# A change to a kernel

A Trainium2 kernel in raw Bass. Each change is traced through the code before it is run; then its result is given, and at the end why.

## The inputs

From the reference program:

~~~python
kernel_name = 'mk_flamingo_gated_d1_seqx_r4_462b58'
~~~

The reference program's inputs, by name, type and shape:

~~~text
x: float32 [16, 128, 512]
ctx_512: float32 [16, 128, 128]
g_xattn: float32 [1]
g_ffn: float32 [1]
L0_xattn_q_norm_w: float32 [512]
L0_xattn_k_norm_w: float32 [128]
L0_xattn_w_out: float32 [512, 512]
L0_ffn_W0: float32 [2048, 512]
L0_ffn_bias0: float32 [2048]
L0_ffn_W1: float32 [512, 2048]
L0_ffn_bias1: float32 [512]
~~~

## The kernel

This version passes the check below.

~~~python
from contextlib import ExitStack
import numpy as np
import concourse.bass as bass
from concourse import mybir
P = 128
SEQS = 16
D = 512
HEADS = 16
GROUPS = 4
PER_GROUP = HEADS // GROUPS
HD = D // HEADS
KV = GROUPS * HD
QK = D + KV
HALF = HD // 2
F = 2048
KC = D // P
FC = F // P
TILES = 4
TOKENS = TILES * P
FFN_GROUPS = SEQS // TILES
EPS = 1e-5
THETA = 10000.0
MASKED = -1e30
W0_PART = 1024
W0_PARTS = KC * F // W0_PART
W1_PART = 2
WARM_UP = 6
W1_PARTS = FC // W1_PART
FP32 = mybir.dt.float32
FP32R = mybir.dt.float32r
FP16 = mybir.dt.float16
ALU = mybir.AluOpType
ACT = mybir.ActivationFunctionType
def build(nc, x, ctx, g_xattn, g_ffn, q_norm_w, k_norm_w, w_out_t, w0_t, bias0_in, w1_t, bias1_in, cos, sin, out):
    stack = ExitStack()
    with stack:
        def sem(name):
            return stack.enter_context(nc.semaphore(name))
        def sb(name, shape, dt=FP32, where=stack):
            return where.enter_context(nc.sbuf_tensor(name, shape, dt))
        x_all = sb("x_all", [P, SEQS, D])
        w0_hi = sb("w0_hi", [P, KC * F], FP32R)
        w0_lo = sb("w0_lo", [P, KC * F], FP32R)
        w0_raw = sb("w0_raw", [P, W0_PART])
        w1_raw = sb("w1_raw", [P, 2, W1_PART * D])
        x2_sums = sb("x2_sums", [P, SEQS, 6])
        gates = sb("gates", [P, 2])
        tanh_gates = sb("tanh_gates", [P, 2])
        minus_half = sb("minus_half", [P, SEQS])
        ident16 = sb("ident16", [P, P], FP16)
        bias0 = sb("bias0", [P, FC])
        bias1 = sb("bias1", [P, D])
        x2_moments = sb("x2_moments", [P, SEQS, 2])
        x2_radicand = sb("x2_radicand", [P, SEQS])
        x2_rnorm = sb("x2_rnorm", [P, SEQS])
        x_normed = sb("x_normed", [P, TILES, D], FP16)
        x_t = sb("x_t", [P, KC, TOKENS], FP32R)
        banks = [stack.enter_context(nc.psum_tensor(f"bank{i}", [P, D], FP32)) for i in range(8)]
        x_banks = [bank[:, :].bitcast(FP16).rearrange("p (a t) -> p a t", a=2) for bank in banks[:2]]
        ps_hidden = banks[2:4]
        x_landed = [sem(f"x_landed{u}") for u in range(2)]
        w0_landed = sem("w0_landed")
        w0_hi_done = sem("w0_hi_done")
        w0_split = sem("w0_split")
        w1_landed = [sem(f"w1_landed{u}") for u in range(2)]
        bias_landed = sem("bias_landed")
        x2_aggregated = sem("x2_aggregated")
        x2_radicand_made = sem("x2_radicand_made")
        x2_rnorm_made = sem("x2_rnorm_made")
        x_normed_made = sem("x_normed_made")
        x_transposed = sem("x_transposed")
        x_copied = sem("x_copied")
        hidden_summed = sem("hidden_summed")
        hidden_rounded = sem("hidden_rounded")
        def x2_statistics(dve, first, end):
            for b in range(first, end):
                last = nc.vector.bn_aggr(x2_moments[:, b, :], x2_sums[:, b, :])
            last.then_inc(x2_aggregated, 1)
            dve.wait_ge(x2_aggregated, 2 if first else 1)
            nc.vector.tensor_scalar(x2_radicand[:, first:end], x2_moments[:, first:end, 1], EPS, None, ALU.add)\
                .then_inc(x2_radicand_made, 1)
        def x2_inverse_root(pool, first, end):
            pool.wait_ge(x2_radicand_made, 2 if first else 1)
            nc.gpsimd.tensor_tensor(x2_rnorm[:, first:end], x2_radicand[:, first:end], minus_half[:, first:end],
                                    ALU.pow).then_inc(x2_rnorm_made, 1)
        def normalise_x2(dve, group):
            after(dve, x_transposed, 2 * group)
            for t in range(TILES):
                nc.vector.tensor_scalar(x_normed[:, t, :], tile(x_all, group, t), tile(x2_moments, group, t)[:, 0:1],
                                        column(x2_rnorm, group, t), ALU.subtract, ALU.mult).then_inc(x_normed_made, 1)
        def transpose_x(pe, group):
            after(pe, x_copied, 2 * group)
            pe.wait_ge(x_normed_made, TILES * group + TILES)
            for k in range(KC):
                for t in range(TILES):
                    last = nc.tensor.transpose(x_banks[k // 2][:, k % 2, t * P:(t + 1) * P],
                                               x_normed[:, t, k * P:(k + 1) * P], ident16[:, :])
                if k % 2:
                    last.then_inc(x_transposed, 1)
        def copy_x_t_dve(dve, group):
            dve.wait_ge(x_transposed, 2 * group + 1)
            after(dve, hidden_summed, FC * group)
            nc.vector.tensor_copy(x_t[:, 0:2, :], x_banks[0]).then_inc(x_copied, 1)
        def copy_x_t_act(act, group):
            act.wait_ge(x_transposed, 2 * group + 2)
            after(act, hidden_summed, FC * group)
            nc.scalar.activation(x_t[:, 2:4, :], x_banks[1], ACT.Copy).then_inc(x_copied, 1)
        def first_product(pe, group, f):
            after(pe, hidden_rounded, group * FC + f - 1)
            if isinstance(group, int) and group == 0 and f in (0, FC // 2):
                pe.wait_ge(w0_split, W0_PARTS if f else W0_PARTS - 1)
            for k in range(KC):
                for half in (w0_hi, w0_lo):
                    last = nc.tensor.matmul(ps_hidden[f % 2][:, :], half[:, k * F + f * P:k * F + (f + 1) * P],
                                            x_t[:, k, :], start=(k == 0 and half is w0_hi),
                                            stop=(k == KC - 1 and half is w0_lo))
            last.then_inc(hidden_summed, 1)
        attention(nc, sem, banks, x, ctx, g_xattn, g_ffn, q_norm_w, k_norm_w, w_out_t, w0_t, w1_t, cos, sin,
                  x_all, w0_hi, w0_lo, w0_raw, w1_raw, x2_sums, gates, tanh_gates, minus_half, ident16,
                  x_landed, w0_landed, w0_hi_done, w0_split, w1_landed, bias0_in, bias1_in, bias0, bias1, bias_landed,
                  x2_statistics, x2_inverse_root, normalise_x2, transpose_x, copy_x_t_dve, copy_x_t_act, first_product,
                  x2_rnorm_made, x_copied)
        feed_forward(nc, sem, banks, w1_t, out, x_all, w0_hi, w0_lo, w1_raw, tanh_gates, bias0, bias1, x_t, w1_landed,
                     bias_landed, x2_rnorm_made, x_copied, hidden_summed, hidden_rounded, x2_sums,
                     x2_statistics, x2_inverse_root, normalise_x2, transpose_x, copy_x_t_dve, copy_x_t_act,
                     first_product)
def after(eng, semaphore, value):
    if not (isinstance(value, int) and value <= 0):
        eng.wait_ge(semaphore, value)
def tile(tensor, group, t):
    if isinstance(group, int):
        return tensor[:, group * TILES + t, :]
    return tensor[:, bass.ds(group * TILES + t, 1), :].rearrange("p a c -> p (a c)")
def column(tensor, group, t):
    if isinstance(group, int):
        return tensor[:, group * TILES + t:group * TILES + t + 1]
    return tensor[:, bass.ds(group * TILES + t, 1)]
def attention(nc, sem, banks, x, ctx, g_xattn, g_ffn, q_norm_w, k_norm_w, w_out_t, w0_t, w1_t, cos_in, sin_in,
              x_all, w0_hi, w0_lo, w0_raw, w1_raw, x2_sums, gates, tanh_gates, minus_half, ident16,
              x_landed, w0_landed, w0_hi_done, w0_split, w1_landed, bias0_in, bias1_in, bias0, bias1, bias_landed,
              x2_statistics, x2_inverse_root, normalise_x2, transpose_x, copy_x_t_dve, copy_x_t_act, first_product,
              x2_rnorm_made, x_copied):
    stack = ExitStack()
    with stack:
        def sb(name, shape, dt=FP32):
            return stack.enter_context(nc.sbuf_tensor(name, shape, dt))
        cos = sb("cos", [P, HD])
        sin = sb("sin", [P, HD])
        norm_w = sb("norm_w", [P, QK])
        rope_cos = sb("rope_cos", [P, QK])
        rope_sin = sb("rope_sin", [P, QK])
        causal = sb("causal", [P, P])
        ident = sb("ident", [P, P])
        w_out = sb("w_out", [P, PER_GROUP, D])
        ctx_all = sb("ctx_all", [P, SEQS, KV])
        x_sums = sb("x_sums", [P, 2, 6])
        k_sums = sb("k_sums", [P, 2, 6])
        x_moments = sb("x_moments", [P, 2, 2])
        k_moments = sb("k_moments", [P, 2, 2])
        k_square = sb("k_square", [P, 2, 1])
        radicand = sb("radicand", [P, 2, 2])
        rnorm = sb("rnorm", [P, 2, 2])
        qk_normed = sb("qk_normed", [P, 2, QK])
        qk_cos = sb("qk_cos", [P, QK])
        qk_sin = sb("qk_sin", [P, QK])
        qk_roped = sb("qk_roped", [P, 2, QK])
        v_tile = sb("v_tile", [P, 2, KV])
        q_t = sb("q_t", [P, 2, D])
        k_diag = sb("k_diag", [P, 2, GROUPS * P])
        probs = sb("probs", [P, 2, HEADS * P])
        minus_max = sb("minus_max", [P, 2, HEADS])
        prob_sum = sb("prob_sum", [P, 2, HEADS])
        inv_sum = sb("inv_sum", [P, 2, HEADS])
        inv_wide = sb("inv_wide", [P, D])
        probs_t = sb("probs_t", [P, PER_GROUP, GROUPS * P])
        inv_sum_t = sb("inv_sum_t", [P, D])
        mixed_t = sb("mixed_t", [P, D])
        wait_slots = sb("wait_slots", [P, 1 + PER_GROUP])
        ones = sb("ones", [P, D])
        ps_scores = banks[:PER_GROUP]
        ps_mixed, ps_proj = banks[6:]
        probs_t_banks = banks[4:6] + ps_scores[2:]
        const_landed = sem("const_landed")
        gates_landed = sem("gates_landed")
        w_out_landed = sem("w_out_landed")
        const_zeroed = sem("const_zeroed")
        const_made = sem("const_made")
        cos_made = sem("cos_made")
        rope_made = sem("rope_made")
        gates_made = sem("gates_made")
        summed = sem("summed")
        aggregated = sem("aggregated")
        squared = sem("squared")
        radicand_made = sem("radicand_made")
        rnorm_made = sem("rnorm_made")
        normed = sem("normed")
        rope_products = sem("rope_products")
        roped = sem("roped")
        v_staged = sem("v_staged")
        qk_transposed = sem("qk_transposed")
        q_copied = sem("q_copied")
        k_copied = sem("k_copied")
        scored = sem("scored")
        masked = sem("masked")
        exped = sem("exped")
        inverted = sem("inverted")
        inv_widened = sem("inv_widened")
        k_zeroed = sem("k_zeroed")
        probs_transposed = sem("probs_transposed")
        probs_copied = [sem(f"probs_copied{u}") for u in range(2)]
        inv_transposed = sem("inv_transposed")
        inv_copied = sem("inv_copied")
        values_applied = sem("values_applied")
        divided = sem("divided")
        projected = sem("projected")
        residual_added = sem("residual_added")
        x2_summed = sem("x2_summed")
        class At:
            def __init__(self, b, half, u):
                self.b, self.half, self.u = b, half, u
        def at(b):
            return At(b, b // 2, b % 2) if 0 <= b < SEQS else None
        def seq(tensor, b):
            return tensor[:, b, :] if isinstance(b, int) else tensor[:, bass.ds(b, 1), :].rearrange("p a c -> p (a c)")
        def steps(eng, step):
            for b in range(2):
                step(lambda k: at(b + k))
            with eng.Fori(1, SEQS // 2 - 1) as i:
                for u in range(2):
                    step(lambda k: At(2 * i + u + k, i + (u + k) // 2, (u + k) % 2))
            for b in range(SEQS - 2, SEQS + 1):
                step(lambda k: at(b + k))
        block = stack.enter_context(nc.Block())
        @block.sync
        def _(sp):
            def load(c):
                after(sp, x_landed[c.u], 32 * c.half)
                sp.dma_start(seq(x_all, c.b), x_of(c.b)).then_inc(x_landed[c.u], 16)
                sp.dma_start(seq(ctx_all, c.b), ctx_of(c.b)).then_inc(x_landed[c.u], 16)
            def x_of(b):
                return x[b, :, :] if isinstance(b, int) else x[bass.ds(b, 1), :, :].rearrange("a p c -> (a p) c")
            def ctx_of(b):
                return ctx[b, :, :] if isinstance(b, int) else ctx[bass.ds(b, 1), :, :].rearrange("a p c -> (a p) c")
            load(at(0))
            sp.dma_start(norm_w[:, 0:D], q_norm_w.partition_broadcast(P)).then_inc(const_landed, 16)
            load(at(1))
            sp.dma_start(w_out[:, :, :].rearrange("p n c -> p (n c)"), w_out_t).then_inc(w_out_landed, 16)
            with sp.Fori(1, SEQS // 2) as i:
                load(At(2 * i, i, 0))
                load(At(2 * i + 1, i, 1))
            sp.dma_start(bias0[:, :], bias0_in).then_inc(bias_landed, 16)
            sp.dma_start(bias1[:, :], bias1_in.partition_broadcast(P)).then_inc(bias_landed, 16)
            per_row = F // W0_PART
            for n in range(W0_PARTS):
                after(sp, w0_split, n)
                k, h = n // per_row, n % per_row
                sp.dma_start(w0_raw[:, :], w0_t[k * P:(k + 1) * P, h * W0_PART:(h + 1) * W0_PART])\
                    .then_inc(w0_landed, 16)
            for n in range(2):
                load_w1(sp, w1_t, w1_raw, w1_landed, n)
        @block.gpsimd
        def _(pool):
            nc.gpsimd.memset(ident[:, :], 0.0).then_inc(const_zeroed, 1)
            nc.gpsimd.memset(ident16[:, :], 0.0).then_inc(const_zeroed, 1)
            nc.gpsimd.memset(causal[:, :], 0.0).then_inc(const_zeroed, 1)
            nc.gpsimd.memset(minus_half[:, :], -0.5).then_inc(const_made, 1)
            nc.gpsimd.memset(ones[:, :], 1.0).then_inc(const_made, 1)
            nc.gpsimd.memset(k_diag[:, :, :], 0.0).then_inc(k_zeroed, 1)
            pool.wait_ge(const_zeroed, 3)
            for m in (ident, ident16):
                nc.gpsimd.affine_select(out=m[:, :], in_=m[:, :], compare_op=ALU.not_equal, fill=1.0, base=0,
                                        pattern=[[-1, P]], channel_multiplier=1).then_inc(const_made, 1)
            nc.gpsimd.affine_select(out=causal[:, :], in_=causal[:, :], compare_op=ALU.is_ge, fill=MASKED, base=0,
                                    pattern=[[-1, P]], channel_multiplier=1).then_inc(const_made, 1)
            pool.wait_ge(const_made, 5)
            def inverse_roots(c):
                pool.wait_ge(radicand_made, 2 * c.b + 2)
                nc.gpsimd.tensor_tensor(rnorm[:, c.u, :], radicand[:, c.u, :], minus_half[:, 0:2], ALU.pow)\
                    .then_inc(rnorm_made, 1)
                pool.wait_ge(normed, 2 * c.b + 2)
            def rope_sines(c, halves_made):
                halves = qk_normed[:, c.u, :].rearrange("p (h s d) -> p h s d", s=2, d=HALF)
                table = rope_sin[:, :].rearrange("p (h s d) -> p h s d", s=2, d=HALF)
                turned = qk_sin[:, :].rearrange("p (h s d) -> p h s d", s=2, d=HALF)
                for s in halves_made:
                    nc.gpsimd.tensor_tensor(turned[:, :, s, :], halves[:, :, 1 - s, :], table[:, :, s, :], ALU.mult)\
                        .then_inc(rope_products, 1)
            def prepare(c):
                inverse_roots(c)
                pool.wait_ge(roped, c.b)
                nc.gpsimd.tensor_tensor(qk_cos[:, :], qk_normed[:, c.u, :], rope_cos[:, :], ALU.mult)\
                    .then_inc(rope_products, 1)
                rope_sines(c, (0, 1))
                pool.wait_ge(rope_products, 3 * c.b + 3)
                after(pool, qk_transposed, 2 * c.b - 2)
                nc.gpsimd.tensor_tensor(qk_roped[:, c.u, :], qk_cos[:, :], qk_sin[:, :], ALU.add).then_inc(roped, 1)
            def stage_values(c):
                after(pool, values_applied, c.b - 1)
                nc.gpsimd.tensor_copy(v_tile[:, c.u, :], seq(ctx_all, c.b)).then_inc(v_staged, 1)
            def widen(c):
                pool.wait_ge(inverted, c.b + 1)
                after(pool, inv_transposed, c.b)
                nc.gpsimd.tensor_tensor(inv_wide[:, :].rearrange("p (h d) -> p h d", d=HD),
                                        inv_sum[:, c.u, :].unsqueeze(2).to_broadcast([P, HEADS, HD]),
                                        ones[:, :].rearrange("p (h d) -> p h d", d=HD), ALU.mult)\
                    .then_inc(inv_widened, 1)
            def step(s):
                back, nxt = s(-1), s(1)
                if back:
                    widen(back)
                if nxt:
                    prepare(nxt)
                    stage_values(nxt)
                if not nxt and s(0):
                    x2_inverse_root(pool, 0, TILES)
            inverse_roots(at(0))
            pool.wait_ge(rope_made, 3)
            rope_sines(at(0), (1,))
            stage_values(at(0))
            steps(pool, step)
        @block.scalar
        def _(act):
            act.dma_start(cos[:, :], cos_in).then_inc(const_landed, 16)
            act.dma_start(sin[:, :], sin_in).then_inc(const_landed, 16)
            act.dma_start(norm_w[:, D:QK], k_norm_w.partition_broadcast(P)).then_inc(const_landed, 16)
            act.dma_start(gates[:, 0:1], g_xattn.partition_broadcast(P)).then_inc(gates_landed, 16)
            act.dma_start(gates[:, 1:2], g_ffn.partition_broadcast(P)).then_inc(gates_landed, 16)
            act.wait_ge(gates_landed, 32)
            nc.scalar.activation(tanh_gates[:, :], gates[:, :], ACT.Tanh).then_inc(gates_made, 1)
            def copy_probs_t(c, n):
                act.wait_ge(probs_transposed, PER_GROUP * c.b + n + 1)
                after(act, values_applied, c.b)
                nc.scalar.activation(probs_t[:, n, :], probs_t_banks[n][:, :], ACT.Copy).then_inc(probs_copied[0], 1)
            def exponentials(c, heads):
                for h in heads:
                    act.wait_ge(masked, HEADS * c.b + h + 1)
                    row = probs[:, c.u, h * P:(h + 1) * P]
                    nc.scalar.activation(row, row, ACT.Exp, bias=minus_max[:, c.u, h:h + 1], scale=-1.0,
                                         accum_out=prob_sum[:, c.u, h:h + 1]).then_inc(exped, 1)
            def step(s):
                front, back = s(0), s(-1)
                if front:
                    c = front
                    act.wait_ge(qk_transposed, 2 * c.b + 1)
                    nc.scalar.activation(q_t[:, c.u, :], ps_mixed[:, :], ACT.Copy).then_inc(q_copied, 1)
                    if back:
                        act.wait_ge(qk_transposed, 2 * c.b + 2)
                        for g in range(GROUPS):
                            rows = slice(g * HD, (g + 1) * HD)
                            nc.scalar.activation(k_diag[rows, c.u, g * P:(g + 1) * P], ps_scores[0][rows, 0:P],
                                                 ACT.Copy).then_inc(k_copied, 1)
                if back:
                    copy_probs_t(back, 0)
                    copy_probs_t(back, 2)
                if front:
                    exponentials(front, range(PER_GROUP))
                if back:
                    act.wait_ge(inv_transposed, back.b + 1)
                    after(act, divided, back.b)
                    nc.scalar.activation(inv_sum_t[:, :], ps_proj[:, :], ACT.Copy).then_inc(inv_copied, 1)
                if front:
                    exponentials(front, range(PER_GROUP, HEADS))
                else:
                    copy_x_t_act(act, 0)
            act.wait_ge(k_zeroed, 1)
            steps(act, step)
            nc.scalar.activation(wait_slots[:, 0:1], tanh_gates[:, 0:1], ACT.Gelu)
        @block.vector
        def _(dve):
            def carry_waits(slot):
                nc.vector.memset(wait_slots[:, slot:slot + 1], 0.0)
            def moments(c):
                dve.wait_ge(x_landed[c.u], 32 * c.half + 32)
                nc.vector.bn_stats(x_sums[:, c.u, :], seq(x_all, c.b)).then_inc(summed, 1)
                nc.vector.bn_stats(k_sums[:, c.u, :], seq(ctx_all, c.b)).then_inc(summed, 1)
                dve.wait_ge(summed, 2 * c.b + 2)
                carry_waits(PER_GROUP)
                nc.vector.bn_aggr(x_moments[:, c.u, :], x_sums[:, c.u, :]).then_inc(aggregated, 1)
                nc.vector.bn_aggr(k_moments[:, c.u, :], k_sums[:, c.u, :]).then_inc(aggregated, 1)
                dve.wait_ge(aggregated, 2 * c.b + 2)
                mean, var = k_moments[:, c.u, 0:1], k_moments[:, c.u, 1:2]
                nc.vector.scalar_tensor_tensor(k_square[:, c.u, :], mean, mean, var, ALU.mult, ALU.add)\
                    .then_inc(squared, 1)
                nc.vector.tensor_scalar(radicand[:, c.u, 0:1], x_moments[:, c.u, 1:2], HD * (1 + EPS), HD * EPS * EPS,
                                        ALU.mult, ALU.add).then_inc(radicand_made, 1)
                dve.wait_ge(squared, c.b + 1)
                nc.vector.tensor_scalar(radicand[:, c.u, 1:2], k_square[:, c.u, :], EPS, None, ALU.add)\
                    .then_inc(radicand_made, 1)
            def normalise(c):
                dve.wait_ge(rnorm_made, c.b + 1)
                after(dve, roped, c.b - 1)
                nc.vector.tensor_scalar(qk_normed[:, c.u, 0:D].rearrange("p (n g d) -> p g n d", g=GROUPS, d=HD),
                                        seq(x_all, c.b).rearrange("p (g n d) -> p g n d", g=GROUPS, d=HD), x_moments[:, c.u, 0:1],
                                        rnorm[:, c.u, 0:1], ALU.subtract, ALU.mult).then_inc(normed, 1)
                nc.vector.tensor_scalar(qk_normed[:, c.u, D:QK], seq(ctx_all, c.b), rnorm[:, c.u, 1:2], None,
                                        ALU.mult).then_inc(normed, 1)
            def mask_and_max(c, heads):
                if 0 in heads:
                    after(dve, probs_transposed, PER_GROUP * c.b - PER_GROUP)
                for n in heads:
                    dve.wait_ge(scored, PER_GROUP * c.b + n + 1)
                    carry_waits(n)
                    for g in range(GROUPS):
                        h = n * GROUPS + g
                        nc.vector.tensor_tensor_reduce(
                            out=probs[:, c.u, h * P:(h + 1) * P], in0=ps_scores[n][:, g * P:(g + 1) * P],
                            in1=causal[:, :], scale=-1.0, scalar=3.0e38, op0=ALU.add, op1=ALU.min,
                            accum_out=minus_max[:, c.u, h:h + 1]).then_inc(masked, 1)
            def copy_probs_t(c, n):
                dve.wait_ge(probs_transposed, PER_GROUP * c.b + n + 1)
                after(dve, values_applied, c.b)
                nc.vector.tensor_copy(probs_t[:, n, :], probs_t_banks[n][:, :]).then_inc(probs_copied[1], 1)
            def split_w0(n):
                if isinstance(n, int):
                    hi, lo = (t[:, n * W0_PART:(n + 1) * W0_PART] for t in (w0_hi, w0_lo))
                else:
                    hi, lo = (t[:, bass.ds(n * W0_PART, W0_PART)] for t in (w0_hi, w0_lo))
                dve.wait_ge(w0_landed, 16 * n + 16)
                nc.vector.tensor_copy(hi, w0_raw[:, :]).then_inc(w0_hi_done, 1)
                dve.wait_ge(w0_hi_done, n + 1)
                nc.vector.tensor_tensor(lo, w0_raw[:, :], hi.bitcast(FP32), ALU.subtract).then_inc(w0_split, 1)
            def sum_x2(c):
                dve.wait_ge(residual_added, c.b + 1)
                nc.vector.bn_stats(seq(x2_sums, c.b), seq(x_all, c.b)).then_inc(x2_summed, 1)
            def step(s):
                front, back, nxt = s(0), s(-1), s(1)
                if back:
                    dve.wait_ge(exped, HEADS * back.b + HEADS)
                    after(dve, inv_widened, back.b - 1)
                    nc.vector.reciprocal(inv_sum[:, back.u, :], prob_sum[:, back.u, :]).then_inc(inverted, 1)
                    copy_probs_t(back, 1)
                    copy_probs_t(back, 3)
                if front and back:
                    mask_and_max(front, (0,))
                if nxt:
                    normalise(nxt)
                if front and not back:
                    mask_and_max(front, (0,))
                if not front:
                    sum_x2(s(-2))
                if front:
                    mask_and_max(front, (1,))
                if back:
                    dve.wait_ge(values_applied, back.b + 1)
                    dve.wait_ge(inv_copied, back.b + 1)
                    nc.vector.tensor_tensor(mixed_t[:, :], ps_mixed[:, :], inv_sum_t[:, :], ALU.mult)\
                        .then_inc(divided, 1)
                if front:
                    mask_and_max(front, (2, 3))
                    if s(-2):
                        sum_x2(s(-2))
                if s(2):
                    moments(s(2))
                if front and front.u and s(-2) and nxt:
                    split_w0(front.half - 1)
                if nxt and not s(2):
                    split_w0(W0_PARTS - 2)
                if nxt and not s(2):
                    x2_statistics(dve, 0, TILES)
                if front and not nxt:
                    dve.wait_ge(x2_rnorm_made, 1)
                    normalise_x2(dve, 0)
                if not front:
                    copy_x_t_dve(dve, 0)
                    split_w0(W0_PARTS - 1)
                if back:
                    dve.wait_ge(projected, back.b + 1)
                    nc.vector.scalar_tensor_tensor(seq(x_all, back.b), ps_proj[:, :], tanh_gates[:, 0:1],
                                                   seq(x_all, back.b), ALU.mult, ALU.add).then_inc(residual_added, 1)
            moments(at(0))
            dve.wait_ge(const_landed, 64)
            w3 = norm_w[:, :].rearrange("p (h s d) -> p h s d", s=2, d=HALF)
            s3 = sin[:, :].rearrange("p (s d) -> p s d", s=2).unsqueeze(1)
            rs = rope_sin[:, :].rearrange("p (h s d) -> p h s d", s=2, d=HALF)
            n = QK // HD
            nc.vector.tensor_tensor(rope_cos[:, :].rearrange("p (h e) -> p h e", e=HD),
                                    norm_w[:, :].rearrange("p (h e) -> p h e", e=HD),
                                    cos[:, :].unsqueeze(1).to_broadcast([P, n, HD]), ALU.mult).then_inc(rope_made, 1)
            for s in range(2):
                nc.vector.tensor_tensor(rs[:, :, s, :], w3[:, :, 1 - s, :],
                                        s3[:, :, s, :].to_broadcast([P, n, HALF]), ALU.mult).then_inc(rope_made, 1)
            normalise(at(0))
            dve.wait_ge(normed, 2)
            dve.wait_ge(rope_made, 3)
            nc.vector.tensor_tensor(qk_cos[:, :], qk_normed[:, 0, :], rope_cos[:, :], ALU.mult).then_inc(rope_products, 1)
            nc.vector.tensor_tensor(qk_sin[:, :].rearrange("p (h s d) -> p h s d", s=2, d=HALF)[:, :, 0, :],
                                    qk_normed[:, 0, :].rearrange("p (h s d) -> p h s d", s=2, d=HALF)[:, :, 1, :],
                                    rs[:, :, 0, :], ALU.mult).then_inc(rope_products, 1)
            dve.wait_ge(rope_products, 3)
            nc.vector.tensor_tensor(qk_roped[:, 0, :], qk_cos[:, :], qk_sin[:, :], ALU.add).then_inc(roped, 1)
            dve.wait_ge(k_zeroed, 1)
            dve.wait_ge(qk_transposed, 2)
            for g in range(GROUPS):
                rows = slice(g * HD, (g + 1) * HD)
                nc.vector.tensor_copy(k_diag[rows, 0, g * P:(g + 1) * P], ps_scores[0][rows, 0:P]).then_inc(k_copied, 1)
            moments(at(1))
            dve.wait_ge(const_made, 5)
            dve.wait_ge(gates_made, 1)
            steps(dve, step)
        @block.tensor
        def _(pe):
            def transpose_qk(c):
                pe.wait_ge(roped, c.b + 1)
                after(pe, divided, c.b - 1)
                for n in range(PER_GROUP):
                    last = nc.tensor.transpose(ps_mixed[:, n * P:(n + 1) * P], qk_roped[:, c.u, n * P:(n + 1) * P], ident[:, :])
                last.then_inc(qk_transposed, 1)
                after(pe, masked, HEADS * c.b)
                nc.tensor.transpose(ps_scores[0][:, 0:P], qk_roped[:, c.u, D:QK], ident[:, :])\
                    .then_inc(qk_transposed, 1)
            def scores(c, heads):
                if 0 in heads:
                    pe.wait_ge(q_copied, c.b + 1)
                    pe.wait_ge(k_copied, GROUPS * (c.b + 1))
                for n in heads:
                    nc.tensor.matmul(ps_scores[n][:, :], q_t[:, c.u, n * P:(n + 1) * P], k_diag[:, c.u, :],
                                     start=True, stop=True).then_inc(scored, 1)
            def transpose_probs(c):
                for n in range(PER_GROUP):
                    pe.wait_ge(exped, HEADS * c.b + GROUPS * (n + 1))
                    if n < 2:
                        after(pe, probs_copied[n], 2 * c.b)
                    for g in range(GROUPS):
                        h = n * GROUPS + g
                        last = nc.tensor.transpose(probs_t_banks[n][:, g * P:(g + 1) * P],
                                                   probs[:, c.u, h * P:(h + 1) * P], ident[:, :])
                    last.then_inc(probs_transposed, 1)
            def transpose_inv_sum(c):
                pe.wait_ge(inv_widened, c.b + 1)
                after(pe, residual_added, c.b)
                for n in range(PER_GROUP):
                    last = nc.tensor.transpose(ps_proj[:, n * P:(n + 1) * P], inv_wide[:, n * P:(n + 1) * P], ident[:, :])
                last.then_inc(inv_transposed, 1)
            def apply_values(c, front):
                pe.wait_ge(v_staged, c.b + 1)
                for u in range(2):
                    pe.wait_ge(probs_copied[u], 2 * c.b + 2)
                if front:
                    pe.wait_ge(q_copied, front.b + 1)
                by_group = probs_t[:, :, :].rearrange("p n (g q) -> p g n q", g=GROUPS)
                for g in range(GROUPS):
                    rows = slice(g * HD, (g + 1) * HD)
                    last = nc.tensor.matmul(ps_mixed[rows, :], v_tile[:, c.u, rows], by_group[:, g, :, :],
                                            start=True, stop=True)
                last.then_inc(values_applied, 1)
            def project(c):
                pe.wait_ge(divided, c.b + 1)
                for n in range(PER_GROUP):
                    last = nc.tensor.matmul(ps_proj[:, :], mixed_t[:, n * P:(n + 1) * P], w_out[:, n, :],
                                            start=(n == 0), stop=(n == PER_GROUP - 1))
                last.then_inc(projected, 1)
            def step(s):
                front, back = s(0), s(-1)
                if front:
                    transpose_qk(front)
                if back:
                    transpose_probs(back)
                if front:
                    scores(front, (0, 1))
                else:
                    transpose_x(pe, 0)
                if back:
                    transpose_inv_sum(back)
                    apply_values(back, front)
                if front:
                    scores(front, (2, 3))
                if back:
                    project(back)
            pe.wait_ge(k_zeroed, 1)
            for _ in range(WARM_UP):
                nc.tensor.matmul(ps_proj[:, :], k_diag[:, 0, 0:P], k_diag[:, 1, :], start=True, stop=True)
            pe.wait_ge(const_made, 5)
            pe.wait_ge(w_out_landed, 16)
            steps(pe, step)
            pe.wait_ge(x_copied, 2)
            first_product(pe, 0, 0)
def load_w1(sp, w1_t, w1_raw, w1_landed, n):
    view = w1_t.rearrange("(m a p) c -> m p a c", a=W1_PART, p=P)
    sp.dma_start(w1_raw[:, n % 2, :].rearrange("p (a c) -> p a c", a=W1_PART), view[n, :, :, :])\
        .then_inc(w1_landed[n % 2], 16)
def feed_forward(nc, sem, banks, w1_t, out, x_all, w0_hi, w0_lo, w1_raw, tanh_gates, bias0, bias1, x_t, w1_landed,
                 bias_landed, x2_rnorm_made, x_copied, hidden_summed, hidden_rounded, x2_sums,
                 x2_statistics, x2_inverse_root, normalise_x2, transpose_x, copy_x_t_dve, copy_x_t_act, first_product):
    stack = ExitStack()
    with stack:
        def sb(name, shape, dt=FP32):
            return stack.enter_context(nc.sbuf_tensor(name, shape, dt))
        w1_hi = sb("w1_hi", [P, FC * D], FP32R)
        w1_lo = sb("w1_lo", [P, FC * D], FP32R)
        hidden16 = sb("hidden16", [P, 2, TOKENS], FP16)
        hidden = [sb(f"hidden{i}", [P, TOKENS], FP32R) for i in range(3)]
        ffn16 = sb("ffn16", [P, TILES, D], FP16)
        ps_hidden, ps_out = banks[2:4], banks[4:]
        hidden_ready = sem("hidden_ready")
        hidden_used = sem("hidden_used")
        w1_hi_done = sem("w1_hi_done")
        last_summed = sem("last_summed")
        w1_split = sem("w1_split")
        tile_summed = sem("tile_summed")
        ffn_rounded = sem("ffn_rounded")
        out_ready = sem("out_ready")
        stored = sem("stored")
        block = stack.enter_context(nc.Block())
        @block.sync
        def _(sp):
            for n in range(2, W1_PARTS):
                sp.wait_ge(w1_split, n - 1)
                load_w1(sp, w1_t, w1_raw, w1_landed, n)
            with sp.Fori(0, FFN_GROUPS) as group:
                for t in range(TILES):
                    sp.wait_ge(out_ready, group * TILES + t + 1)
                    sp.dma_start(out[bass.ds(group * TILES + t, 1), :, :].rearrange("a p c -> (a p) c"),
                                 tile(x_all, group, t)).then_inc(stored, 16)
            sp.wait_ge(stored, 16 * SEQS)
        @block.gpsimd
        def _(pool):
            x2_inverse_root(pool, TILES, SEQS)
        @block.scalar
        def _(act):
            def activate(group, f):
                step = group * FC + f
                act.wait_ge(hidden_summed, step + 1)
                nc.scalar.activation(hidden16[:, f % 2, :], ps_hidden[f % 2][:, :], ACT.Gelu,
                                     bias=bias0[:, f:f + 1]).then_inc(hidden_rounded, 1)
                act.wait_ge(hidden_rounded, step + 1)
                if f >= 3:
                    act.wait_ge(hidden_used, (FC - 1) * group + f - 2)
                else:
                    after(act, tile_summed, TILES * group)
                nc.scalar.activation(hidden[f % 3][:, :], hidden16[:, f % 2, :], ACT.Copy).then_inc(hidden_ready, 1)
            act.wait_ge(bias_landed, 32)
            for f in range(FC):
                activate(0, f)
            with act.Fori(1, FFN_GROUPS) as group:
                copy_x_t_act(act, group)
                for f in range(FC):
                    activate(group, f)
        @block.vector
        def _(dve):
            def split_w1(n):
                part = slice(n * W1_PART * D, (n + 1) * W1_PART * D)
                dve.wait_ge(w1_landed[n % 2], 16 * (n // 2) + 16)
                nc.vector.tensor_copy(w1_hi[:, part], w1_raw[:, n % 2, :]).then_inc(w1_hi_done, 1)
                dve.wait_ge(w1_hi_done, n + 1)
                nc.vector.tensor_tensor(w1_lo[:, part], w1_raw[:, n % 2, :], w1_hi[:, part].bitcast(FP32),
                                        ALU.subtract).then_inc(w1_split, 1)
            def round_tile(group, t):
                dve.wait_ge(tile_summed, TILES * group + t + 1)
                nc.vector.tensor_tensor(ffn16[:, t, :], ps_out[t][:, :], bias1[:, :], ALU.add).then_inc(ffn_rounded, 1)
            def add_residual(group, t):
                dve.wait_ge(ffn_rounded, TILES * group + t + 1)
                row = tile(x_all, group, t)
                nc.vector.scalar_tensor_tensor(row, ffn16[:, t, :], tanh_gates[:, 1:2], row, ALU.mult, ALU.add)\
                    .then_inc(out_ready, 1)
            def finish(group):
                for t in range(TILES):
                    round_tile(group, t)
                for t in range(TILES):
                    add_residual(group, t)
                dve.wait_ge(out_ready, TILES * group + TILES)
            def last_finish(group):
                for t in range(TILES):
                    round_tile(group, t)
                    add_residual(group, t)
            split_w1(0)
            nc.vector.bn_stats(x2_sums[:, SEQS - 1, :], x_all[:, SEQS - 1, :]).then_inc(last_summed, 1)
            split_w1(1)
            dve.wait_ge(last_summed, 1)
            x2_statistics(dve, TILES, SEQS)
            for n in range(2, W1_PARTS):
                split_w1(n)
            dve.wait_ge(x2_rnorm_made, 2)
            dve.wait_ge(bias_landed, 32)
            with dve.Fori(0, FFN_GROUPS - 1) as group:
                normalise_x2(dve, group + 1)
                copy_x_t_dve(dve, group + 1)
                finish(group)
            last_finish(FFN_GROUPS - 1)
        @block.tensor
        def _(pe):
            def second_product(group, f, t, last_of_block):
                if f == 0 and t == 0:
                    after(pe, ffn_rounded, TILES * group)
                for half in (w1_hi, w1_lo):
                    last = nc.tensor.matmul(ps_out[t][:, :], hidden[f % 3][:, t * P:(t + 1) * P],
                                            half[:, f * D:(f + 1) * D], start=(f == 0 and half is w1_hi),
                                            stop=(f == FC - 1 and half is w1_lo))
                if f == FC - 1:
                    last.then_inc(tile_summed, 1)
                elif last_of_block:
                    last.then_inc(hidden_used, 1)
            def second_products(group, f):
                pe.wait_ge(hidden_ready, group * FC + f + 1)
                pe.wait_ge(w1_split, f // W1_PART + 1)
                for t in range(TILES):
                    second_product(group, f, t, t == TILES - 1)
            def products(group):
                pe.wait_ge(x_copied, 2 * group + 2)
                for f in range(FC):
                    if f or not isinstance(group, int):
                        first_product(pe, group, f)
                    if f:
                        second_products(group, f - 1)
                    if f == FC // 2:
                        transpose_x(pe, group + 1)
                second_products(group, FC - 1)
            def last_products(group):
                pe.wait_ge(x_copied, 2 * group + 2)
                for f in range(FC):
                    first_product(pe, group, f)
                    if 0 < f < FC - 2:
                        second_products(group, f - 1)
                second_products(group, FC - 3)
                for t in range(TILES):
                    for f in range(FC - 2, FC):
                        if t == 0:
                            pe.wait_ge(hidden_ready, group * FC + f + 1)
                        second_product(group, f, t, t == TILES - 1)
            products(0)
            with pe.Fori(1, FFN_GROUPS - 1) as group:
                products(group)
            last_products(FFN_GROUPS - 1)
def rope_tables():
    inv_freq = np.float32(1.0) / np.float32(THETA) ** (np.arange(0, HD, 2, dtype=np.float32) / np.float32(HD))
    freqs = np.outer(np.arange(P, dtype=np.float32), inv_freq.astype(np.float32)).astype(np.float32)
    cos = np.concatenate([np.cos(freqs), np.cos(freqs)], -1).astype(np.float32)
    sin = np.concatenate([-np.sin(freqs), np.sin(freqs)], -1).astype(np.float32)
    return cos, sin
def kernel(x, ctx_512, g_xattn, g_ffn, L0_xattn_q_norm_w, L0_xattn_k_norm_w, L0_xattn_w_out, L0_ffn_W0,
           L0_ffn_bias0, L0_ffn_W1, L0_ffn_bias1):
    import concourse.bacc as bacc
    from concourse.bass_utils import run_bass_kernel_spmd
    cos, sin = rope_tables()
    w_out_t = np.asarray(L0_xattn_w_out).T.reshape(GROUPS, PER_GROUP, HD, D).transpose(0, 2, 1, 3)
    arrays = {
        "x": x, "ctx": ctx_512, "g_xattn": g_xattn, "g_ffn": g_ffn,
        "q_norm_w": np.asarray(L0_xattn_q_norm_w).reshape(GROUPS, PER_GROUP, HD).transpose(1, 0, 2).reshape(D), "k_norm_w": L0_xattn_k_norm_w,
        "w_out_t": w_out_t.reshape(P, PER_GROUP * D),
        "w0_t": np.asarray(L0_ffn_W0).T,
        "bias0": np.asarray(L0_ffn_bias0).reshape(FC, P).T,
        "w1_t": np.asarray(L0_ffn_W1).T,
        "bias1": L0_ffn_bias1, "cos": cos, "sin": sin,
    }
    arrays = {f"in_{k}": np.ascontiguousarray(v) for k, v in arrays.items()}
    nc = bacc.Bacc("TRN2", target_bir_lowering=False, num_devices=1)
    args = [nc.dram_tensor(k, v.shape, mybir.dt.from_np(v.dtype), kind="ExternalInput").ap() for k, v in arrays.items()]
    out = nc.dram_tensor("out_0", (SEQS, P, D), FP32, kind="ExternalOutput").ap()
    build(nc, *args, out)
    r = run_bass_kernel_spmd(nc, [arrays], core_ids=[0])
    return r.results[0]["out_0"]
~~~

## The check

Each version is built for the chip and then run in the instruction-level simulator with its race detector on. The run must end, and the outputs must be finite and agree with the reference within bounds. A version can fail by a data race, a semaphore race, a deadlock, NaN or inf, wrong values, a read of memory that it has not written, or a refusal by the build. The simulator fills memory that was never written with NaN and refuses most reads of bytes that still belong to an earlier tile. The race detector takes semaphore waits and drains, with what follows from them, as order. Queue order serves between TensorE's matmuls and transposes, except in the row-tile case below; on another engine it does not order a compute instruction's write after an earlier compute instruction's read, whatever the distance. It also counts as data races, when nothing orders them, two engines on one PSUM bank and 32-partition quadrant, reads included; two matmuls from different row tiles of one tiling mode into one bank and quadrant; and two Pool instructions in which different Q7 cores both read or both write the same 16 partitions, the cores being counted from each operand's start partition. A wait on an engine's compute instruction covers its earlier compute instructions. Most reads of SBUF or PSUM bytes last written under another tensor's name are refused, padding included.

## Change 1, to the kernel above

~~~diff
--- before.py
+++ after.py
@@ -24,7 +24,7 @@
 W0_PART = 1024
 W0_PARTS = KC * F // W0_PART
 W1_PART = 2
-WARM_UP = 6
+WARM_UP = 5
 W1_PARTS = FC // W1_PART
 FP32 = mybir.dt.float32
 FP32R = mybir.dt.float32r
@@ -430,12 +430,10 @@
                     nc.vector.reciprocal(inv_sum[:, back.u, :], prob_sum[:, back.u, :]).then_inc(inverted, 1)
                     copy_probs_t(back, 1)
                     copy_probs_t(back, 3)
-                if front and back:
+                if front:
                     mask_and_max(front, (0,))
                 if nxt:
                     normalise(nxt)
-                if front and not back:
-                    mask_and_max(front, (0,))
                 if not front:
                     sum_x2(s(-2))
                 if front:
@@ -599,6 +597,7 @@
         tile_summed = sem("tile_summed")
         ffn_rounded = sem("ffn_rounded")
         out_ready = sem("out_ready")
+        pool_out_ready = sem("pool_out_ready")
         stored = sem("stored")
         block = stack.enter_context(nc.Block())
         @block.sync
@@ -606,15 +605,28 @@
             for n in range(2, W1_PARTS):
                 sp.wait_ge(w1_split, n - 1)
                 load_w1(sp, w1_t, w1_raw, w1_landed, n)
-            with sp.Fori(0, FFN_GROUPS) as group:
+            with sp.Fori(0, FFN_GROUPS - 1) as group:
                 for t in range(TILES):
                     sp.wait_ge(out_ready, group * TILES + t + 1)
                     sp.dma_start(out[bass.ds(group * TILES + t, 1), :, :].rearrange("a p c -> (a p) c"),
                                  tile(x_all, group, t)).then_inc(stored, 16)
+            group = FFN_GROUPS - 1
+            for t in range(TILES):
+                if t % 2:
+                    sp.wait_ge(out_ready, group * TILES + t // 2 + 1)
+                else:
+                    sp.wait_ge(pool_out_ready, t // 2 + 1)
+                sp.dma_start(out[group * TILES + t, :, :], tile(x_all, group, t)).then_inc(stored, 16)
             sp.wait_ge(stored, 16 * SEQS)
         @block.gpsimd
         def _(pool):
             x2_inverse_root(pool, TILES, SEQS)
+            group = FFN_GROUPS - 1
+            for t in range(0, TILES, 2):
+                pool.wait_ge(ffn_rounded, TILES * group + t + 1)
+                row = tile(x_all, group, t)
+                nc.gpsimd.scalar_tensor_tensor(row, ffn16[:, t, :], tanh_gates[:, 1:2], row, ALU.mult, ALU.add)\
+                    .then_inc(pool_out_ready, 1)
         @block.scalar
         def _(act):
             def activate(group, f):
@@ -661,7 +673,8 @@
             def last_finish(group):
                 for t in range(TILES):
                     round_tile(group, t)
-                    add_residual(group, t)
+                    if t % 2:
+                        add_residual(group, t)
             split_w1(0)
             nc.vector.bn_stats(x2_sums[:, SEQS - 1, :], x_all[:, SEQS - 1, :]).then_inc(last_summed, 1)
             split_w1(1)
~~~

### Trace

1. The diff, in order.
   - `WARM_UP` goes from 6 to 5: fewer matmuls into `ps_proj` (bank 7), reading `k_diag`.
   - DVE `step`: `mask_and_max(front, (0,))` now always precedes `normalise(nxt)`. The order differs only at b=0. It touches `ps_scores[0]`, `probs`, `minus_max`, `scored`, `masked`.
   - New semaphore `pool_out_ready`.
   - SP: the store loop covers groups 0..2. Group 3 is unrolled, odd t waiting on `out_ready`, even t on `pool_out_ready`.
   - Pool: two `scalar_tensor_tensor` on rows 12 and 14 of `x_all`, reading `ffn16` and `tanh_gates`, after `ffn_rounded`.
   - DVE `last_finish`: `add_residual` only for odd t.

2. Warm-up. The five matmuls each use `start=True, stop=True` and increment nothing, so no count depends on six. Bank 7 is next written by `transpose_inv_sum(0)` on the same PE queue, full-height on both sides. `pe.wait_ge(k_zeroed, 1)` still covers the `k_diag` read. Nothing depends on the sixth.

3. Does the early mask at b=0 deadlock? DVE waits `scored >= 1`.
   - PE reaches that matmul after `roped >= 1`, which DVE incremented before `steps`. It also needs `q_copied >= 1`, from ACT after `qk_transposed >= 1`, and `k_copied >= 4`, from the four DVE copies before `steps`.
   - `const_made >= 5` comes from Pool before it blocks on anything of b=1. `w_out_landed` comes from SP, whose loads of sequences 0 and 1 need no `x_landed` wait (value 0).
   - Pool meanwhile sits in `prepare(at(1))`: `radicand_made >= 4` is met by `moments(at(1))`, then it waits `normed >= 4`, which is `normalise(1)`. DVE reaches that after the mask.
   - Heads 0..3 need only that one score matmul. No edge leads from `scored` 1 back to `normalise(1)`, so there is no cycle.

4. Does the swapped order lose a data order at b=0?
   - The mask reads bank 0 after `scored` 1, `causal` after `const_made` 5, and writes `probs[:, 0, 0:512]` and `minus_max[:, 0, 0:4]`, neither written before.
   - `normalise(1)` writes `qk_normed[:, 1, :]`, also untouched, and reads `x_moments[:, 1]` after `aggregated >= 4` and `rnorm` after `rnorm_made >= 2`.
   - The two share no bytes. `wait_slots` column 0 is written here and again at b=1. Between them DVE waits `exped >= 16`, which follows ACT's waits on `masked`, later than the first memset. Columns 1..3 keep their places.
   - For b=1 onward, including the `Fori` trips and b=15, the old code already ran the mask first. At b=16 `front` is None on both sides.

5. `ffn_rounded` counts. Groups 0..2 give 12. In `last_finish` DVE does round 0 (13), round 1 (14), add 1, round 2 (15), round 3 (16), add 3. Pool waits 12+0+1=13 for t=0 and 12+2+1=15 for t=2. Only DVE increments it, in queue order. Value 13 means `ffn16[:, 0]` is written, and 15 means `ffn16[:, 2]`. DVE's remaining adds wait 14 and 16. Counts match.

6. `out_ready` counts. After group 2 it is 12. Add 1 makes 13 and add 3 makes 14. SP waits `12 + 1//2 + 1 = 13` for t=1 and `12 + 3//2 + 1 = 14` for t=3. For `pool_out_ready` it waits 1 at t=0 and 2 at t=2, which are Pool's two increments. `stored` gets 12+4=16 DMAs, 256 in all, against `16 * SEQS` = 256. In `finish`, DVE's last wait is for 4*2+4=12. No wait asks for 15 or 16.

7. Could Pool touch row 12 while DVE still reads it? The last DVE readers of row 12 are `normalise_x2(dve, 3)` in the trip group=2 and the earlier statistics. All are queued before round 0 of group 3, and a wait on an engine's compute instruction covers its earlier compute instructions. The residual write of row 12 in `attention` is older still. Row 14 goes the same way under 15. DVE's adds at that time write rows 13 and 15, separate columns of `x_all`. No pair overlaps.

8. Is `ffn16` rewritten under Pool's read? Group 3 is the last, and its later rounds write slots 1, 2 and 3. Pool reads slot 0, and slot 2 only after its write. The earlier DVE read of slot 0 in group 2 is followed by `dve.wait_ge(out_ready, 12)` before round 0 overwrites it. That holds.

9. Who wrote `tanh_gates` for Pool, which has no `gates_made` wait? ACT wrote it. DVE waited `gates_made >= 1` before `steps`, and its round 0 increment follows. Pool's wait for 13 therefore carries the order transitively.

10. Pool against Pool. The previous Pool instruction reads `x2_radicand` and writes `x2_rnorm`, disjoint from the new operands. Both new instructions start at partition 0, over 128 partitions, so core k serves the same 16 partitions in each. The Trainium skill, on the GPSIMD engine, gives that mapping and warns only about reading what a different core wrote. Rows 12 and 14 are disjoint, and neither instruction reads the other's output.

11. Legality. All operands are in SBUF: fp16 `ffn16[:, t, :]` [128,512], an fp32 [128,1] scalar, and fp32 row in and out. The PSUM operand stays with DVE in `round_tile`, as Pool has no PSUM access. Whether Pool takes this two-operator form, the Trainium skill does not say. The form is ordinary elementwise arithmetic with a pointer scalar, the operator pair is mult then add, and nothing printed forbids it. This remains the unproved point. Port sharing between DVE and GpSimd is a lock that costs time. Values match: fp16 in, fp32 product and sum, the same formula as DVE's.

12. Stores. `out[12 + t, :, :]` is [P, D], as is `tile(x_all, 3, t)`, integer-indexed. Each DMA is issued after a completion count from the engine that wrote its row. The rows are distinct, and nothing writes them afterwards. Bank reads in `round_tile` still wait `tile_summed` 13..16, one bank per t, and PE is then on the next bank. SBUF growth is none, and one semaphore is added.

13. Weighing. The riskiest new access is Pool's in-place update of rows 12 and 14, closed by `pool.wait_ge(ffn_rounded, TILES * group + t + 1)`, which covers DVE's earlier uses. The reordered mask has its inputs without `normalise(1)`, and every counter reaches its waited value. What is left is a possible build refusal of the Pool instruction, with no printed support. The forecast is a pass.

Verdict before the run: it passes the check (chance of passing: 80 in 100).

### Result

The version was refused by the build.

~~~text
ValueError: I-1733: Engine Pool is invalid for TensorScalarPtr instruction. Must be DVE. A scalar_tensor_tensor runs only on the Vector engine (DVE), and the compiler refuses the program. Use nc.vector.scalar_tensor_tensor
  line 761, in kernel: build(nc, *args, out)
  line 123, in build: feed_forward(nc, sem, banks, w1_t, out, x_all, w0_hi, w0_lo, w1_raw, tanh_gates, bias0, bias1, x_t, w1_landed,
  line 621, in feed_forward: @block.gpsimd
  line 628, in _: nc.gpsimd.scalar_tensor_tensor(row, ffn16[:, t, :], tanh_gates[:, 1:2], row, ALU.mult, ALU.add)\
~~~

## Trying a fix

The message says that Pool is invalid for a TensorScalarPtr instruction and that `scalar_tensor_tensor` runs only on DVE. Its line 628 is the `nc.gpsimd.scalar_tensor_tensor` call that change 1 put into the second block for rows 12 and 14. Step 11 left this form unproved and expected it to be accepted; no wait or count is involved. A repair can compute `ffn16 * tanh + row` on Pool in a form it accepts. Pool already runs `tensor_tensor` with a broadcast operand in `widen`, so one multiply and one add serve, with an fp32 scratch between them. The add reads what the multiply wrote, so a semaphore wait is needed. Returning rows 12 and 14 to DVE would undo the change. Every other printed `scalar_tensor_tensor` is on `nc.vector`.

~~~diff
--- before.py
+++ after.py
@@ -589,4 +589,5 @@
         hidden = [sb(f"hidden{i}", [P, TOKENS], FP32R) for i in range(3)]
         ffn16 = sb("ffn16", [P, TILES, D], FP16)
+        pool_gated = sb("pool_gated", [P, 2, D])
         ps_hidden, ps_out = banks[2:4], banks[4:]
         hidden_ready = sem("hidden_ready")
@@ -598,4 +599,5 @@
         ffn_rounded = sem("ffn_rounded")
         out_ready = sem("out_ready")
+        pool_gated_made = sem("pool_gated_made")
         pool_out_ready = sem("pool_out_ready")
         stored = sem("stored")
@@ -626,6 +628,8 @@
                 pool.wait_ge(ffn_rounded, TILES * group + t + 1)
                 row = tile(x_all, group, t)
-                nc.gpsimd.scalar_tensor_tensor(row, ffn16[:, t, :], tanh_gates[:, 1:2], row, ALU.mult, ALU.add)\
-                    .then_inc(pool_out_ready, 1)
+                nc.gpsimd.tensor_tensor(pool_gated[:, t // 2, :], ffn16[:, t, :],
+                                        tanh_gates[:, 1:2].to_broadcast([P, D]), ALU.mult).then_inc(pool_gated_made, 1)
+                pool.wait_ge(pool_gated_made, t // 2 + 1)
+                nc.gpsimd.tensor_tensor(row, pool_gated[:, t // 2, :], row, ALU.add).then_inc(pool_out_ready, 1)
         @block.scalar
         def _(act):
~~~

Both Pool instructions are now `tensor_tensor`. The waits for 1 and 2 on `pool_gated_made` meet the two multiplies, and each row has its own scratch slot, so no slot is rewritten. The scratch adds 4096 bytes per partition to about 204000, below the usable 208 KiB. The new risks are the fp16 and fp32 input pair on Pool and the broadcast of a `[P, 1]` column; both look ordinary, so a pass is likely. Chance of passing: 88 in 100.

The patched version passed the check.

The run confirms that the build accepts the two `tensor_tensor` calls per row and that the check passes; the patched version was not run on a chip. The patch cures the fault for the check, and Pool still updates rows 12 and 14. It gives up the fused form: each row now takes a multiply, a wait on `pool_gated_made` and an add, with the extra buffer `pool_gated`.

## Why change 1 failed

The deciding rule is that an instruction must be one that its engine accepts, whatever its operands, counts and order. The rule comes from the build's refusal. In the kernel before the change, `scalar_tensor_tensor` was issued on `nc.vector` in `moments`, in the attention residual and in `add_residual`; that choice of engine protected those lines.

On a chip. The build refuses this version, so no program exists and nothing reaches a chip.

The trace in hindsight. Step 11 went wrong: "The form is ordinary elementwise arithmetic with a pointer scalar, the operator pair is mult then add, and nothing printed forbids it." It called the point unproved, yet took being elementwise, and having found no prohibition, as grounds to expect the instruction on Pool; step 13 then forecast a pass.

The printed code gave a warning, though no proof. Before the change, Pool's arithmetic there consists of `tensor_tensor` calls, while every `scalar_tensor_tensor` is on `nc.vector`. Moving the call to `nc.gpsimd` was thus a new pairing of engine and instruction, and step 13 left it as a residual risk while it was the deciding point.

The counts in steps 5 and 6 recount correctly.

To carry over. When a change moves an instruction to another engine, as this one moved `scalar_tensor_tensor` from `nc.vector` to `nc.gpsimd`, check that the new engine accepts that instruction; correct waits and counts do not settle it. The build allows this one on the Vector engine only.
